# A change to a kernel

A Trainium2 kernel in raw Bass. Each change is traced through the code before it is run; then its result is given, and at the end why.

## The kernel

This version passes the check below. Parts that the changes do not touch are left out, as marked.

~~~python
import concourse.bass as bass
from concourse import mybir
from contextlib import ExitStack
import numpy as np
def relative_bucket_runs(distances, buckets, max_distance):
    exact = buckets // 2
    n = np.arange(1, distances, dtype=np.int32)
    large = exact + (np.log(n.astype(np.float32) / np.float32(exact))
                     / np.float32(np.log(max_distance / exact)) * np.float32(buckets - exact)).astype(np.int32)
    bucket = np.where(n < exact, n, np.minimum(large, buckets - 1))
    runs = []
    for d, k in zip(n.tolist(), bucket.tolist()):
# ... lines 13 to 17 left out
class Chain:
    def __init__(self, eng, sem, wait_apart):
        self.wait_apart = wait_apart
        self.eng, self.sem, self.base, self.n, self.loops = eng, sem, 0, 0, []
# ... lines 22 to 29 left out
    def enter(self, trip, steps):
        self.loops.append((self.base, self.n, steps))
        self.base, self.n = trip * steps + (self.base + self.n), 0
    def leave(self, trips):
        base, n, steps = self.loops.pop()
        assert self.n == steps, (self.n, steps)
        self.base, self.n = base, n + trips * steps
def early_fusion_kernel(nc, x, txt, tok_W1, tok_b1, tok_W2, tok_b2, ln1_w, Wq, Wk, Wv, rel_bias, scale, Wo,
# ... lines 38 to 40 left out
    B, C, IMG, _ = x.shape
    TXT, D = txt.shape[1], txt.shape[2]
    PS = 16
    GP = IMG // PS
    NP_ = GP * GP
    S = NP_ + TXT
    T = S // 2
    LASTP = NP_ - T
    N = B * S
    PAIRS = B // 2
    NT = 4
    W = NT * T
    NTILES = N // T
    H = scale.shape[0]
    HD = D // H
    HV = HD + 1
    HP = 64
    NBUCK = rel_bias.shape[0]
    KC = D // 128
    HID = W1.shape[1]
    MC = HID // 128
    NE = Wr.shape[1]
    CAP = max(4, -(-2 * N // NE))
    GROUPS = CAP // W
    SLOTC = CAP // T
    R = 128 // NE
    GT = NTILES // R
    SEG = GT * T
    KROW = C * PS
    HALF = PS // 2
# ... lines 71 to 73 left out
    LT = NTILES // GROUPS
    SAFE = 75.0
    assert CAP == GROUPS * W and T <= 128 and LASTP > 0 and NTILES == R * GT and SLOTC == 32
    xd = nc.dram_tensor("xn_rows", (N, XW), F32)
# ... lines 78 to 81 left out
    with ctx:
        def sb(name, shape, dt=F32, stack=ctx):
            return stack.enter_context(nc.sbuf_tensor(name, shape, dt))
        def sem(name):
            return ctx.enter_context(nc.semaphore(name))
        logits = sb("logits", [T, NTILES, NE])
# ... lines 88 to 103 left out
        def s1(name, shape, dt=F32):
            return sb(name, shape, dt, p1)
        w1t = s1("w1t", [2 * KROW, HALF, D])
        w2t = s1("w2t", [128, KC, D])
        b1t = s1("b1t", [128, KC])
        b2t = s1("b2t", [T, D])
        wqkv = s1("wqkv", [128, KC, 3 * D])
        wo = s1("wo", [128, KC, D])
        w1m = s1("w1m", [128, KC, HID])
        w2m = s1("w2m", [128, MC, D])
        wr = s1("wr", [128, KC, NE])
# ... lines 115 to 123 left out
        img = [s1(f"img{b}", [2 * KROW, GP * IMG]) for b in range(2)]
        hid = s1("hid", [128, KC, 2 * NP_])
        h0 = s1("h0", [T, NT, D])
        xa = s1("xa", [T, NT, D])
        xs = s1("xs", [T, NT, D])
        xsT = s1("xsT", [128, KC, W])
# ... lines 130 to 134 left out
        qkT = s1("qkT", [128, H // 2, 2, W], F16)
        v1 = s1("v1", [T, NT, H, HV])
        p0 = [s1(f"p0_{k}", [T, 2, QW]) for k in range(2)]
        pm = [s1(f"pm_{k}", [T, 2, QW]) for k in range(2)]
        nwt = s1("nwt", [T, NT * 2 * H])
        ident_h = s1("ident_h", [T, T], F16)
# ... lines 141 to 147 stand in the diff
        xn2 = s1("xn2", [T, NT, D])
        st = s1("st", [T, NT, 6])
        mv1 = s1("mv1", [T, NT, 2])
        mv2 = s1("mv2", [T, NT, 2])
        lt = s1("lt", [T, 6, NT])
# ... lines 153 to 196 left out
        SC = [pb(f"SC{k}", [128, 2, 512]) for k in range(2)]
        Y = [pb(f"Y{k}", [128, 512]) for k in range(2)]
        weights_in, consts_in = sem("weights_in"), sem("consts_in")
        pool_consts = sem("pool_consts")
        zrow_ready, rows_out, toeplitz_in = sem("zrow_ready"), sem("rows_out"), sem("toeplitz_in")
        table_diff, table_exp, setup_done = sem("table_diff"), sem("table_exp"), sem("setup_done")
        img_in = [sem(f"img_in{b}") for b in range(2)]
        text_in = sem("text_in")
        filled = [sem(f"filled{k}") for k in range(2)]
        evacuated = [sem(f"evacuated{k}") for k in range(2)]
        ln1_stats, ln1_scales, xs_done = sem("ln1_stats"), sem("ln1_scales"), sem("xs_done")
# ... lines 208 to 213 stand in the diff
        dve_step, pool_step = sem("dve_step"), sem("pool_step")
        exps_done, score_ready, score_stored = sem("exps_done"), sem("score_ready"), sem("score_stored")
        shifted = sem("shifted")
        scoreT_filled, counts_ready, counts_summed = sem("scoreT_filled"), sem("counts_ready"), sem("counts_summed")
        offs_ready, offs_summed, pos_ready, posT_filled, pos_copied = (
            sem("offs_ready"), sem("offs_summed"), sem("pos_ready"), sem("posT_filled"), sem("pos_copied"))
        phase2_init = sem("phase2_init")
        onehot_ready, onehot_used, list_filled, list_done = (
            sem("onehot_ready"), sem("onehot_used"), sem("list_filled"), sem("list_done"))
        idx_ready = sem("idx_ready")
        gathered = [sem(f"gathered{k}") for k in range(2)]
        scattered = [sem(f"scattered{k}") for k in range(2)]
        expert_in = [sem(f"expert_in{k}") for k in range(2)]
        fb2_in = sem("fb2_in")
        filled2 = [sem(f"filled2_{k}") for k in range(4)]
# ... lines 229 to 264 stand in the diff
        X2T_AT, ROUTER_AT = 8, 10
        NG = H
        def pe_block(part, key, ins):
            ins.then_inc(filled[part.bank(*key)], 1)
        def pe_transposes(part, key, src):
            part.wait_free(pe, *key)
# ... lines 271 to 290 stand in the diff
                at = b * NP_ + half * T
                for m in range(KC):
                    last = pe.matmul(part.g("tok2", b)[0:n, half * D:(half + 1) * D], hid[:, m, at:at + n],
                                     w2t[:, m, :], start=m == 0, stop=m == KC - 1)
            pe_block(part, ("tok2", b), last)
# ... lines 296 to 316 left out
        def pe_qkT(part, j, c):
# ... lines 318 to 322 left out
            dst = part.g(*key)[:, 0:W].bitcast(F16)
# ... lines 324 to 329 left out
        def pe_scores(part, j, g, first):
# ... lines 331 to 335 left out
            for hh in range(2):
                lo = HP * hh
                rows = slice(lo, lo + HP)
                o = b * S
                dst = SC[g % 2]
# ... lines 341 to 363 left out
        def pe_w1(part, m):
            if m == 0:
                for c in range(KC):
                    part.wait_evacuated(pe, "y2T", c)
            part.wait_free(pe, "w1", m)
            for c in range(KC):
# ... lines 370 to 387 stand in the diff
                pe_scores(part, j, g, first)
                pe_qkT(part, j, g + 2)
            for g in range(NG):
                if g + 2 < NG:
# ... lines 392 to 401 stand in the diff
            for c in range(KC):
                pe_transposes(part, ("yT", c), lambda t: yn[:, t, c * 128:(c + 1) * 128])
        def pe_wo(part, j):
            for c in range(KC):
                part.wait_evacuated(pe, "yT", c)
            for b in range(2):
                part.wait_free(pe, "wo", b)
                for half in range(2):
                    t = 2 * b + half
                    for c in range(KC):
                        last = pe.matmul(part.g("wo", b)[0:T, half * D:(half + 1) * D], yT[:, c, t * T:(t + 1) * T],
                                         wo[:, c, :], start=c == 0, stop=c == KC - 1)
                pe_block(part, ("wo", b), last)
        def pe_y2T(part, j):
            for b in range(2):
# ... lines 417 to 437 stand in the diff
        NBLK = len(BLK)
        assert NBLK % 4 == 0
        def bank2(key):
# ... lines 441 to 443 left out
        def wait_evacuated2(eng, n, key):
            eng.wait_ge(evacuated2[bank2(key)], count2(n, key) + 1)
        def wait_free2(eng, n, key):
            eng.wait_ge(evacuated2[bank2(key)], n * (NBLK // 4) + ((2 + BLK[key]) // 4 + 1))
# ... lines 448 to 451 left out
        def _(sp):
            for half in range(2):
                for c in range(C):
                    src = tok_W1[c * PS * PS:(c + 1) * PS * PS, :].rearrange("(y x) d -> y x d", x=PS)
                    lo = half * KROW + c * PS
# ... lines 457 to 461 left out
            sp.dma_start(b2t[:, :], tok_b2.partition_broadcast(T)).then_inc(weights_in, 16)
            def load_images(j):
                for b in range(2):
                    for half in range(2):
                        for c in range(C):
                            lo = half * KROW + c * PS
                            src = x[2 * j + b] if isinstance(j, int) else x[bass.ds(2 * j + b, 1)].rearrange("o c y x -> (o c) y x")
                            src = src[c].rearrange("(g r) x -> r g x", r=PS)
                            n = IMG - half * HALF
# ... lines 471 to 481 stand in the diff
                sp.wait_ge(xn2_done, j + 2)
                dst = xd[bass.ds(j * W, W), 0:D] if not isinstance(j, int) else xd[j * W:(j + 1) * W, 0:D]
                sp.dma_start(dst.rearrange("(t p) d -> p t d", p=T), xn2[:, :, :]).then_inc(xn2_stored, 16)
            load_images(0)
            load_text(0)
            sp.wait_ge(zrow_ready, 1)
            pitch = 2 * S - 1 + T
            sp.dma_start(bass.AP(zrow_d, 0, [[T * pitch, H], [pitch + 1, T], [1, 2 * S - 1]]),
# ... lines 490 to 494 left out
            for k in range(2):
                h = k * (H // 2)
                m = mtmp[k][:, 0:H // 2 * QW].rearrange("p (h q) -> p h q", q=QW)
                sp.dma_start(bias_t[:, h:h + H // 2, 0:S], toep(h, S)).then_inc(toeplitz_in, 16)
                sp.dma_start(bias_t[:, h:h + H // 2, S:QW], toep(h, T)).then_inc(toeplitz_in, 16)
                sp.dma_start(m[:, :, 0:S], mx(h, 0, S)).then_inc(toeplitz_in, 16)
                sp.dma_start(m[:, :, S:QW], mx(h, T, T)).then_inc(toeplitz_in, 16)
# ... lines 502 to 523 stand in the diff
                sp.dma_start(we2[e][:, :, :], fW2[e].rearrange("(c p) n -> p c n", p=128)).then_inc(expert_in[e], 16)
            sp.dma_start(fb2b[:, :, :], fb2.partition_broadcast(T)).then_inc(fb2_in, 16)
            sp.wait_ge(score_ready, 1)
            sp.dma_start(xd[:, D:XW].rearrange("(t p) e -> p t e", p=T), score[:, :, :]).then_inc(score_stored, 16)
            for e in range(2, NE):
                n = (e - 2) * GROUPS + GROUPS - 1
                sp.wait_ge(filled2[bank2(("w2", 1))], count2(n, ("w2", 1)))
                sp.dma_start(we1[e % 2][:, :, :], fW1[e].rearrange("(c p) n -> p c n", p=128)).then_inc(expert_in[e % 2], 16)
                sp.dma_start(we2[e % 2][:, :, :], fW2[e].rearrange("(c p) n -> p c n", p=128)).then_inc(expert_in[e % 2], 16)
            sp.wait_ge(h1_stored, 16 * (PAIRS + 1))
            sp.wait_ge(xn2_stored, 16 * (PAIRS + 1))
            sp.wait_ge(score_stored, 16)
        @block.tensor
        def _(eng):
# ... lines 538 to 560 stand in the diff
                pe_w1(part, EARLY)
# ... lines 562 to 577 stand in the diff
                last = pe.transpose(SC[1][:, g // 4, (g % 4) * T:(g % 4 + 1) * T], by_group[:, g, :],
                                    ident[0:T, 0:T])
            last.then_inc(scoreT_filled, 1)
            with eng.Fori(0, 30) as k:
# ... lines 582 to 659 left out
        def act_evacuate(part, key, dst, cols=W):
            part.wait_filled(act, *key)
            act.copy(dst, part.g(*key)[0:dst.shape[0], 0:cols]).then_inc(evacuated[part.bank(*key)], 1)
        @block.scalar
        def _(eng):
            with nc.allow_non_contiguous_dma(reason="small vectors of weights"):
# ... lines 666 to 670 left out
                act.dma_start(b1t[:, :], tok_b1.rearrange("(c p) -> p c", p=128)).then_inc(consts_in, 16)
                for e in range(NE):
                    act.dma_start(fb1c[:, e, :], fb1[e].rearrange("(m p) -> p m", p=128)).then_inc(consts_in, 16)
            def qkT_evacuate(eng, part, c):
# ... lines 675 to 684 stand in the diff
            def queries_keys(part, j):
                if part.kind != "first":
                    act.wait_ge(qk_normed, j)
                for t in range(NT):
                    act_evacuate(part, ("qk", t), qkraw[:, t, :], 2 * D)
            def high_parts(j):
                for t in range(NT):
# ... lines 692 to 698 stand in the diff
                    if not (first and g < 2):
                        act.wait_ge(probs_done, NG * j + (g - 1))
# ... lines 701 to 708 stand in the diff
                    for half in range(2):
                        t = 2 * b + half
                        last = act.activation(junk[:, t, :], y2[:, t, :], ACT.Square, scale=D ** -0.5,
                                              accum_out=ss2[:, t:t + 1])
                last.then_inc(y2_sums, 1)
            def y2_transposed(part):
                for c in range(KC):
                    act_evacuate(part, ("y2T", c), yT[:, c, :])
            def relu(part, ms):
                for m in ms:
                    part.wait_filled(act, "w1", m)
                    act.activation(hT[:, m, :], part.g("w1", m)[:, 0:W], ACT.Relu).then_inc(evacuated[part.bank("w1", m)], 1)
# ... lines 721 to 744 stand in the diff
                xs_transposed(part)
                relu(part, [EARLY])
# ... lines 747 to 759 stand in the diff
            act.copy(xgT[:, 0, :], G2[0][:, 0:W]).then_inc(evacuated2[0], 1)
            with eng.Fori(0, NE) as e:
                with eng.Fori(0, GROUPS) as g:
                    n = e * GROUPS + g
                    for m in range(MC):
                        key = ("w1", m)
                        act.wait_ge(filled2[bank2(key)], count2(n, key))
                        bias = fb1c[:, :, :].rearrange("p e m -> p (e m)")[:, bass.ds(e * MC + m, 1)]
                        act.activation(hTe[:, m, :], G2[bank2(key)][:, 0:W], ACT.Gelu,
                                       bias=bias).then_inc(evacuated2[bank2(key)], 1)
# ... lines 770 to 774 left out
        def _(eng):
            chain = Chain(dve, dve_step, lambda: wait_apart(dve))
# ... lines 777 to 819 left out
            def evacuate(part, key, dst, cols=W):
                part.wait_filled(dve, *key)
                dve.tensor_copy(dst, part.g(*key)[0:dst.shape[0], 0:cols]).then_inc(evacuated[part.bank(*key)], 1)
            def stats(src, mv, done):
                for t in range(NT):
                    last = dve.bn_stats(st[:, t, :], src[:, t, :])
                step(last, apart=True)
                for t in range(NT):
                    last = dve.bn_aggr(mv[:, t, :], st[:, t, :])
# ... lines 829 to 835 stand in the diff
                    dve.tensor_tensor(h0[0:LASTP, 2 * b + 1, :], part.g("tok2", b)[0:LASTP, D:2 * D],
                                      b2t[0:LASTP, :], ALU.add).then_inc(evacuated[part.bank("tok2", b)], 1)
                for b in range(2):
                    part.wait_evacuated(dve, "tok2", b)
                dve.wait_ge(text_in, 16 * (j + 1))
                stats(h0, mv1, ln1_stats)
            def front_b(part, j):
                dve.wait_ge(ln1_scales, j + 1)
                for t in range(NT):
                    last = dve.tensor_scalar(xs[:, t, :], h0[:, t, :], mv1[:, t, 0:1], lt[:, 5, t:t + 1],
# ... lines 846 to 853 stand in the diff
                    step(dve.tensor_tensor(sqb[:, :], qkraw[:, t, :], qkraw[:, t, :], ALU.mult))
                    return dve.reduce_sum(ss[:, t, :], sqb[:, :].rearrange("p (h d) -> p h d", d=HD), AX.X)
                def values(b):
                    part.wait_filled(dve, "v", b)
                    src = part.g("v", b)[0:T, :].rearrange("p (t h d) -> p t h d", t=2, d=HD)
                    dve.tensor_copy(v1[:, 2 * b:2 * b + 2, :, 0:HD], src).then_inc(evacuated[part.bank("v", b)], 1)
# ... lines 860 to 890 left out
            def normalise_outputs(j, b):
# ... lines 892 to 896 left out
                for half in range(2):
                    y = Y[half][0:T, 0:H * HV].rearrange("p (h d) -> p h d", d=HV)
                    dst = yn[:, 2 * b + half, :].rearrange("p (h d) -> p h d", d=HD)
# ... lines 900 to 902 left out
            def relu(part, ms):
                for m in ms:
                    part.wait_filled(dve, "w1", m)
                    dve.tensor_scalar(hT[:, m, :], part.g("w1", m)[:, 0:W], 0.0, None,
                                      ALU.max).then_inc(evacuated[part.bank("w1", m)], 1)
            def mlp_out(part, j, b):
                dve.wait_ge(r2_done, j + 1)
                dve.wait_ge(hy_done, 2 * (j + 1))
                part.wait_filled(dve, "w2", b)
                for half in range(2):
                    t = 2 * b + half
                    last = dve.scalar_tensor_tensor(hy[:, t, :], part.g("w2", b)[0:T, half * D:(half + 1) * D],
# ... lines 915 to 922 stand in the diff
                dve.wait_ge(xn2_stored, 16 * (j + 1))
                for t in range(NT):
                    last = dve.tensor_scalar(xn2[:, t, :], hy[:, t, :], mv2[:, t, 0:1], rstd2[:, t:t + 1],
# ... lines 926 to 943 stand in the diff
                    dve.wait_ge(exp_done, NG * j + (g + 1))
                    if not (first and g < 2):
                        dve.wait_ge(pv_done, NG * j + (g - 1))
                    dve.tensor_tensor(pm[g % 2][:, :, :], p0[g % 2][:, :, :], bias_t[:, 2 * pair:2 * pair + 2, :],
                                      ALU.mult).then_inc(probs_done, 1)
                    if g % 2 == 0 and g + 3 < H // 2:
# ... lines 950 to 956 stand in the diff
                normalise_outputs(j, 1)
            part = Part("first", 0)
# ... lines 959 to 976 stand in the diff
            relu(part, range(4, MC))
            mlp_out(part, j, 0)
# ... lines 979 to 986 stand in the diff
            dve.wait_ge(phase2_init, 1)
            dve.tensor_tensor(score[:, :, :], logits[:, :, :], smax[:, :].unsqueeze(2).to_broadcast([T, NTILES, NE]),
                              ALU.subtract).then_inc(shifted, 1)
            dve.memset(bitv[:, :], float(1 << 29))
            dve.memset(thr[:, :], 0)
            dve.memset(slot_a[:, NE, :], 0.0)
            dve.memset(slot_b[:, NE, :], -1.0)
# ... lines 994 to 1036 left out
            for k in range(2):
                src = SC[1][0:T, k, :].rearrange("p (g r e) -> p g r e", g=GT // 2, e=NE)
                dst = posi[:, :, :].rearrange("p (r g) e -> p g r e", g=GT)[:, k * (GT // 2):(k + 1) * (GT // 2)]
# ... lines 1040 to 1047 left out
            def onehots(k, n, tile_at, wait=True):
# ... lines 1049 to 1052 left out
                ts = iota_b[:, bass.ds(tile_at, LT)].unsqueeze(2).to_broadcast([T, LT, SLOTC])
# ... lines 1054 to 1058 left out
            def close_list(e):
                dve.wait_ge(onehot_used, (e + 1) * GROUPS)
                step(dve.tensor_scalar(idx_t[:, :], Y[0][0:T, SLOTC:2 * SLOTC], float(T), None, ALU.mult))
                dst = idx_all[:, bass.ds(e * SLOTC, SLOTC)]
# ... lines 1063 to 1069 left out
            def group(e, half_n, k, q, last_of_expert):
# ... lines 1071 to 1077 left out
                for b in range(2):
                    key = ("w2", b)
                    dve.wait_ge(filled2[bank2(key)], count2(n, key))
                    bias = fb2b[:, :, :].rearrange("p e d -> p (e d)")[:, bass.ds(e * D, D)]
# ... lines 1082 to 1104 left out
        def _(eng):
            chain = Chain(pool, pool_step, lambda: wait_apart(pool))
# ... lines 1107 to 1125 left out
            def first_norm(j):
# ... lines 1127 to 1130 left out
                step(pool.tensor_tensor(lt[:, 2, :], lt[:, 2, :], mv1[:, :, 1], ALU.mult))
                step(pool.tensor_tensor(lt[:, 3, :], lt[:, 2, :], rms_eps[:, 0:NT], ALU.add))
                step(rsqrt(lt[:, 4, :], lt[:, 3, :], NT))
                pool.tensor_tensor(lt[:, 5, :], lt[:, 4, :], lt[:, 1, :], ALU.mult).then_inc(ln1_scales, 1)
            def residuals(part, j):
                pool.wait_ge(h1_stored, 16 * (j + 1))
                pool.wait_ge(xn2_done, j + 1)
# ... lines 1138 to 1144 stand in the diff
                rsqrt(r2[:, :], ss2[:, :], NT).then_inc(r2_done, 1)
            def second_norm(j):
                pool.wait_ge(ln2_stats, j + 1)
                step(pool.tensor_tensor(rstd2[:, :], mv2[:, :, 1], ln_eps[:, 0:NT], ALU.add))
                rsqrt(rstd2[:, :], rstd2[:, :], NT).then_inc(ln2_scales, 1)
            def high_parts_again(j):
                for t in range(NT):
                    scaled = NT * j + (t + 1)
                    if not isinstance(scaled, int):
                        scaled = pool.snap(pool.to_reg(scaled))
                        wait_apart(pool)
                    pool.wait_ge(qk_scaled, scaled)
                    for s, at in ((0, 2 * HD), (H, HD)):
                        src = qkraw[:, t, s * HD:(s + H) * HD].rearrange("p (h d) -> p h d", d=HD)
# ... lines 1159 to 1173 stand in the diff
            def gather(n, k):
                step(pool.tensor_copy(idx_cur[k][:, :], idx_all[:, bass.ds(n * NT, NT)]), apart=True)
                for t in range(NT):
                    pool.indirect_dma_start(
                        out=xg[k][:, t, :], out_offset=None, in_=xd[:, :],
                        in_offset=bass.IndirectOffsetOnAxis(ap=idx_cur[k][:, t:t + 1], axis=0)).then_inc(gathered[k], 16)
# ... lines 1180 to 1251 left out
~~~

## The check

Each version is built for the chip and then run in the instruction-level simulator with its race detector on. The run must end, and the outputs must be finite and agree with the reference within bounds. A version can fail by a data race, a semaphore race, a deadlock, NaN or inf, wrong values, a read of memory that it has not written, or a refusal by the build. The simulator fills memory that was never written with NaN and refuses most reads of bytes that still belong to an earlier tile. The race detector takes semaphore waits and drains, with what follows from them, as order. Queue order serves between TensorE's matmuls and transposes, except in the row-tile case below; on another engine it does not order a compute instruction's write after an earlier compute instruction's read, whatever the distance. It also counts as data races, when nothing orders them, two engines on one PSUM bank and 32-partition quadrant, reads included; two matmuls from different row tiles of one tiling mode into one bank and quadrant; and two Pool instructions in which different Q7 cores both read or both write the same 16 partitions, the cores being counted from each operand's start partition. A wait on an engine's compute instruction covers its earlier compute instructions. Most reads of SBUF or PSUM bytes last written under another tensor's name are refused, padding included.

## Change 1, to the kernel above

~~~diff
--- before.py
+++ after.py
@@ -141,7 +141,8 @@
         yrec = s1("yrec", [T, 2, H])
         yn = s1("yn", [T, NT, D])
         yT = s1("yT", [128, KC, W])
-        y2 = s1("y2", [T, NT, D])
+        y2 = yn
+        h0_copy = s1("h0_copy", [T, NT, D])
         hy = s1("hy", [T, NT, D])
         junk = s1("junk", [T, NT, D], BF16)
         hT = s1("hT", [128, MC, W])
@@ -208,6 +209,7 @@
         qk_scaled, qk_high, qk_copied, qk_normed = sem("qk_scaled"), sem("qk_high"), sem("qk_copied"), sem("qk_normed")
         scores_done, exp_done, probs_done, pv_done, y_normed = (
             sem("scores_done"), sem("exp_done"), sem("probs_done"), sem("pv_done"), sem("y_normed"))
+        h0_kept, xa_done = sem("h0_kept"), sem("xa_done")
         hy_done, y2_sums, r2_done = sem("hy_done"), sem("y2_sums"), sem("r2_done")
         ln2_stats, ln2_scales, xn2_done = sem("ln2_stats"), sem("ln2_scales"), sem("xn2_done")
         h1_stored, xn2_stored = sem("h1_stored"), sem("xn2_stored")
@@ -229,36 +231,53 @@
         evacuated2 = [sem(f"evacuated2_{k}") for k in range(4)]
         contrib_done = sem("contrib_done")
         QKV = [("qk", 0), ("qk", 1), ("v", 0), ("qk", 2), ("qk", 3), ("v", 1)]
-        QKT = [("qkT", c) for c in range(H // 2)]
-        ROUTER = [("x2T", 0), ("x2T", 1), ("rt", 0), ("rt", 1)]
-        EARLY = 4
+        BANKED = {
+            "front": ([("xsT", 1)], [("xsT", 0)]),
+            "qkv": ([("qk", 0), ("v", 0), ("qk", 3)], [("qk", 1), ("qk", 2), ("v", 1)]),
+            "qkT": ([("qkT", 1), ("qkT", 3)], [("qkT", 0), ("qkT", 2)] + [("qkT", c) for c in range(4, H // 2)]),
+            "after": ([("yT", 1), ("wo", 0), ("y2T", 0)], [("yT", 0), ("wo", 1), ("y2T", 1)]),
+            "router": [("x2T", 0), ("x2T", 1), ("rt", 0)],
+        }
+        EARLY = 3
+        w1_blocks = lambda k, lo, hi: [("w1", m) for m in range(lo, hi) if m % 2 == k]
+        body = (
+            [("tok2", 0)] + BANKED["after"][0] + w1_blocks(0, 0, EARLY) + BANKED["front"][0] + BANKED["qkv"][0]
+            + w1_blocks(0, EARLY, MC) + [("w2", 0)] + BANKED["qkT"][0] + [("w2", 1)] + BANKED["router"],
+            [("yT", 0), ("tok2", 1)] + BANKED["after"][1][1:] + w1_blocks(1, 0, EARLY) + BANKED["front"][1]
+            + w1_blocks(1, EARLY, EARLY + 1) + BANKED["qkv"][1] + w1_blocks(1, EARLY + 1, MC) + BANKED["qkT"][1],
+        )
         ORDER = {
-            "first": [("tok1", 0), ("tok1", 1), ("tok2", 0), ("tok2", 1), ("xsT", 0), ("xsT", 1)] + QKV + QKT,
-            "body": [("tok1", 0), ("yT", 0), ("yT", 1), ("tok1", 1), ("wo", 0), ("wo", 1), ("tok2", 0),
-                     ("y2T", 0), ("y2T", 1), ("tok2", 1)] + [("w1", m) for m in range(EARLY)]
-                    + [("xsT", 0), ("xsT", 1), ("w1", EARLY)] + QKV + [("w1", m) for m in range(EARLY + 1, MC)]
-                    + [("w2", 0), ("w2", 1)] + QKT + ROUTER,
-            "last": [("yT", 0), ("yT", 1), ("wo", 0), ("wo", 1), ("y2T", 0), ("y2T", 1)]
-                    + [("w1", m) for m in range(MC)] + [("w2", 0), ("w2", 1)] + ROUTER,
+            "first": ([("tok1", 0), ("tok2", 0)] + BANKED["front"][0] + BANKED["qkv"][0] + BANKED["qkT"][0] + [("next", 1)],
+                      [("tok1", 1), ("tok2", 1)] + BANKED["front"][1] + BANKED["qkv"][1] + BANKED["qkT"][1] + [("next", 0)]),
+            "body": (body[0] + [("next", 1)], body[1] + [("next", 0)]),
+            "final": body,
+            "last": (BANKED["after"][0] + w1_blocks(0, 0, MC) + [("w2", 0), ("w2", 1)] + BANKED["router"],
+                     BANKED["after"][1] + w1_blocks(1, 0, MC)),
         }
-        nf, nb = len(ORDER["first"]), len(ORDER["body"])
-        assert nf % 2 == 0 and nb % 2 == 0
         class Part:
             def __init__(self, kind, i):
                 self.kind, self.i, self.order = kind, i, ORDER[kind]
-                self.base = 0 if kind == "first" else nf // 2 + (i - 1) * (nb // 2)
+                count = lambda k: [len(blocks) for blocks in ORDER[k]]
+                if kind == "first":
+                    self.base = [0, 0]
+                elif kind == "last":
+                    self.base = [f + (PAIRS - 2) * b + e for f, b, e in zip(count("first"), count("body"), count("final"))]
+                else:
+                    self.base = [f + (i - 1) * b for f, b in zip(count("first"), count("body"))]
             def bank(self, *key):
-                return self.order.index(key) % 2
+                return 0 if key in self.order[0] else 1
             def count(self, *key):
-                return self.base + (self.order.index(key) // 2 + 1)
+                k = self.bank(*key)
+                return self.base[k] + (self.order[k].index(key) + 1)
             def wait_filled(self, eng, *key):
                 eng.wait_ge(filled[self.bank(*key)], self.count(*key))
             def wait_evacuated(self, eng, *key):
                 eng.wait_ge(evacuated[self.bank(*key)], self.count(*key))
             def wait_free(self, eng, *key):
-                n = self.order.index(key)
-                if self.kind != "first" or n >= 2:
-                    eng.wait_ge(evacuated[n % 2], self.base + n // 2)
+                k = self.bank(*key)
+                n = self.order[k].index(key)
+                if self.kind != "first" or n >= 1:
+                    eng.wait_ge(evacuated[k], self.base[k] + n)
             def g(self, *key):
                 return G[self.bank(*key)]
         pe = nc.tensor
@@ -271,20 +290,24 @@
             for t in range(NT):
                 last = pe.transpose(part.g(*key)[:, t * T:(t + 1) * T], src(t), ident[0:T, 0:T])
             pe_block(part, key, last)
-        def pe_tok1(part, j, m):
-            if m == 0:
-                for b in range(2):
-                    pe.wait_ge(img_in[b], 16 * 2 * C * (j + 1))
-            part.wait_free(pe, "tok1", m)
-            for b in range(2):
-                for q in range(HALF):
-                    last = pe.matmul(part.g("tok1", m)[:, b * NP_:(b + 1) * NP_], w1t[:, q, m * 128:(m + 1) * 128],
-                                     img[b][:, q:q + PS * (NP_ - 1) + 1:PS], start=q == 0, stop=q == HALF - 1)
-            pe_block(part, ("tok1", m), last)
+        def pe_tok1(part, key, steps):
+            m = key[1]
+            if steps[0] == 0:
+                part.wait_free(pe, *key)
+            for step_ in steps:
+                b, q = step_ // HALF, step_ % HALF
+                last = pe.matmul(part.g(*key)[:, b * NP_:(b + 1) * NP_], w1t[:, q, m * 128:(m + 1) * 128],
+                                 img[b][:, q:q + PS * (NP_ - 1) + 1:PS], start=q == 0, stop=q == HALF - 1)
+            if steps[-1] == 2 * HALF - 1:
+                pe_block(part, key, last)
         def pe_tok2(part, j, b):
             if b == 0:
-                for m in range(KC):
-                    part.wait_evacuated(pe, "tok1", m)
+                if part.kind == "first":
+                    for m in range(KC):
+                        part.wait_evacuated(pe, "tok1", m)
+                else:
+                    for k in range(2):
+                        pe.wait_ge(evacuated[k], part.base[k])
             part.wait_free(pe, "tok2", b)
             for half in range(2):
                 n = T if half == 0 else LASTP
@@ -370,18 +393,25 @@
                 last = pe.matmul(part.g("w1", m)[:, 0:W], w1m[:, c, m * 128:(m + 1) * 128], yT[:, c, :],
                                  start=c == 0, stop=c == KC - 1)
             pe_block(part, ("w1", m), last)
-        def pe_w2(part):
-            for m in range(MC - 2, MC):
-                part.wait_evacuated(pe, "w1", m)
-            for b in range(2):
+        def pe_w2(part, b, quarters=range(4)):
+            if b == 0:
+                for m in range(MC - 2, MC):
+                    part.wait_evacuated(pe, "w1", m)
+            if quarters[0] == 0:
                 part.wait_free(pe, "w2", b)
-                for half in range(2):
-                    t = 2 * b + half
-                    for m in range(MC):
-                        last = pe.matmul(part.g("w2", b)[0:T, half * D:(half + 1) * D], hT[:, m, t * T:(t + 1) * T],
-                                         w2m[:, m, :], start=m == 0, stop=m == MC - 1)
+            for q in quarters:
+                half = q // 2
+                t = 2 * b + half
+                for m in range(MC // 2 * (q % 2), MC // 2 * (q % 2 + 1)):
+                    last = pe.matmul(part.g("w2", b)[0:T, half * D:(half + 1) * D], hT[:, m, t * T:(t + 1) * T],
+                                     w2m[:, m, :], start=m == 0, stop=m == MC - 1)
+            if quarters[-1] == 3:
                 pe_block(part, ("w2", b), last)
-        def pe_attention(part, j, first):
+        NEXT_AT = {4 + n: (0, range(lo, hi)) for n, (lo, hi) in enumerate(
+            ((0, 3), (3, 6), (6, 9), (9, 12), (12, 14), (14, 16)))}
+        NEXT_AT.update({12 + n: (1, range(4 * n, 4 * n + 4)) for n in range(4)})
+        def pe_attention(part, j):
+            first = part.kind == "first"
             for g in range(2):
                 pe_qkT(part, j, g)
             for g in range(2):
@@ -392,10 +422,19 @@
                     pe_scores(part, j, g + 2, first)
                 if g + 4 < H // 2:
                     pe_qkT(part, j, g + 4)
-                if not first and g == X2T_AT:
-                    pe_x2T(part, j - 1)
-                if not first and g == ROUTER_AT:
-                    pe_router(part, j - 1)
+                if not first:
+                    if g < 4:
+                        pe_w2(part, 1, [g])
+                    if X2T_AT <= g < X2T_AT + KC:
+                        pe_x2T(part, j - 1, g - X2T_AT)
+                    if g == ROUTER_AT:
+                        pe_router(part, j - 1)
+                if part.kind != "final" and g in NEXT_AT:
+                    m, steps = NEXT_AT[g]
+                    if g == 4:
+                        for b in range(2):
+                            pe.wait_ge(img_in[b], 16 * 2 * C * (j + 2))
+                    pe_tok1(part, ("next", m), steps)
                 pe_pv(part, j, g, first)
         def pe_yT(part, j):
             pe.wait_ge(y_normed, 2 * (j + 1))
@@ -417,21 +456,18 @@
                 part.wait_evacuated(pe, "wo", b)
             for c in range(KC):
                 pe_transposes(part, ("y2T", c), lambda t: y2[:, t, c * 128:(c + 1) * 128])
-        def pe_x2T(part, j):
-            pe.wait_ge(xn2_done, j + 2)
-            for c in range(KC):
-                pe_transposes(part, ("x2T", c), lambda t: xn2[:, t, c * 128:(c + 1) * 128])
+        def pe_x2T(part, j, c):
+            if c == 0:
+                pe.wait_ge(xn2_done, j + 2)
+            pe_transposes(part, ("x2T", c), lambda t: xn2[:, t, c * 128:(c + 1) * 128])
         def pe_router(part, j):
-            for c in range(KC):
-                part.wait_evacuated(pe, "x2T", c)
-            for b in range(2):
-                part.wait_free(pe, "rt", b)
-                for half in range(2):
-                    t = 2 * b + half
-                    for c in range(KC):
-                        last = pe.matmul(part.g("rt", b)[0:T, half * NE:(half + 1) * NE], xsT[:, c, t * T:(t + 1) * T],
-                                         wr[:, c, :], start=c == 0, stop=c == KC - 1)
-                pe_block(part, ("rt", b), last)
+            part.wait_evacuated(pe, "x2T", KC - 1)
+            part.wait_free(pe, "rt", 0)
+            for t in range(NT):
+                for c in range(KC):
+                    last = pe.matmul(part.g("rt", 0)[0:T, t * NE:(t + 1) * NE], xsT[:, c, t * T:(t + 1) * T],
+                                     wr[:, c, :], start=c == 0, stop=c == KC - 1)
+            pe_block(part, ("rt", 0), last)
         G2 = [G[0], G[1], SC[0][:, 0, :], SC[0][:, 1, :]]
         BLK = {**{("w1", m): m for m in range(MC)}, ("xT", 0): MC, ("xT", 1): MC + 1, ("w2", 0): MC + 2,
                ("w2", 1): MC + 3}
@@ -471,11 +507,13 @@
                             dst = img[b][lo:lo + PS, :].rearrange("p (g x) -> p g x", x=IMG)
                             sp.dma_start(dst[:, :, 0:n], src[:, :, half * HALF:]).then_inc(img_in[b], 16)
             def load_text(j):
+                if not (isinstance(j, int) and j == 0):
+                    sp.wait_ge(h0_kept, j)
+                    sp.wait_ge(xa_done, j)
                 src = txt[2 * j:2 * j + 2] if isinstance(j, int) else txt[bass.ds(2 * j, 2)]
                 sp.dma_start(h0[LASTP:T, 1:NT:2, :], src.rearrange("b s d -> s b d")).then_inc(text_in, 16)
             def store_h1(part, j):
-                for b in range(2):
-                    part.wait_evacuated(sp, "w2", b)
+                part.wait_evacuated(sp, "w2", 1)
                 dst = out_rows[bass.ds(j * W, W)] if not isinstance(j, int) else out_rows[j * W:(j + 1) * W]
                 sp.dma_start(dst.rearrange("(t p) d -> p t d", p=T), hy[:, :, :]).then_inc(h1_stored, 16)
             def store_xn2(j):
@@ -502,22 +540,20 @@
             first = Part("first", 0)
             first.wait_filled(sp, "tok1", 1)
             load_images(1)
-            with sp.Fori(1, PAIRS - 1) as i:
+            load_text(1)
+            first.wait_filled(sp, "next", 1)
+            load_images(2)
+            with sp.Fori(1, PAIRS - 2) as i:
                 part = Part("body", i)
-                sp.wait_ge(hy_done, 2 * i)
-                load_text(i)
-                part.wait_filled(sp, "tok1", 1)
-                load_images(i + 1)
+                load_text(i + 1)
                 store_h1(part, i - 1)
                 store_xn2(i - 1)
-            i = PAIRS - 1
-            part = Part("body", i)
-            sp.wait_ge(hy_done, 2 * i)
-            load_text(i)
-            store_h1(part, i - 1)
-            store_xn2(i - 1)
-            store_h1(Part("last", PAIRS), PAIRS - 1)
-            store_xn2(PAIRS - 1)
+                part.wait_filled(sp, "next", 1)
+                load_images(i + 2)
+            load_text(PAIRS - 1)
+            for i, kind in ((PAIRS - 2, "body"), (PAIRS - 1, "final"), (PAIRS, "last")):
+                store_h1(Part(kind, i), i - 1)
+                store_xn2(i - 1)
             sp.wait_ge(phase2_init, 1)
             for e in range(2):
                 sp.dma_start(we1[e][:, :, :], fW1[e].rearrange("(c p) n -> p c n", p=128)).then_inc(expert_in[e], 16)
@@ -538,23 +574,22 @@
             pe.wait_ge(weights_in, 16 * 15)
             pe.wait_ge(pool_consts, 6)
             part = Part("first", 0)
+            for b in range(2):
+                pe.wait_ge(img_in[b], 16 * 2 * C)
             for m in range(KC):
-                pe_tok1(part, 0, m)
+                pe_tok1(part, ("tok1", m), range(2 * HALF))
             for b in range(2):
                 pe_tok2(part, 0, b)
             pe.wait_ge(setup_done, 1)
             pe_xsT(part, 0)
             pe_qkv(part, 0)
-            pe_attention(part, 0, True)
-            with eng.Fori(1, PAIRS) as i:
-                part = Part("body", i)
-                pe_tok1(part, i, 0)
+            pe_attention(part, 0)
+            def iteration(part, i):
+                pe_tok2(part, i, 0)
                 pe_yT(part, i - 1)
-                pe_tok1(part, i, 1)
+                pe_tok2(part, i, 1)
                 pe_wo(part, i - 1)
-                pe_tok2(part, i, 0)
                 pe_y2T(part, i - 1)
-                pe_tok2(part, i, 1)
                 for m in range(EARLY):
                     pe_w1(part, m)
                 pe_xsT(part, i)
@@ -562,16 +597,21 @@
                 pe_qkv(part, i)
                 for m in range(EARLY + 1, MC):
                     pe_w1(part, m)
-                pe_w2(part)
-                pe_attention(part, i, False)
+                pe_w2(part, 0)
+                pe_attention(part, i)
+            with eng.Fori(1, PAIRS - 1) as i:
+                iteration(Part("body", i), i)
+            iteration(Part("final", PAIRS - 1), PAIRS - 1)
             part = Part("last", PAIRS)
             pe_yT(part, PAIRS - 1)
             pe_wo(part, PAIRS - 1)
             pe_y2T(part, PAIRS - 1)
             for m in range(MC):
                 pe_w1(part, m)
-            pe_w2(part)
-            pe_x2T(part, PAIRS - 1)
+            for b in range(2):
+                pe_w2(part, b)
+            for c in range(KC):
+                pe_x2T(part, PAIRS - 1, c)
             pe_router(part, PAIRS - 1)
             pe.wait_ge(score_ready, 2)
             for g in range(GT):
@@ -675,10 +715,10 @@
                 part.wait_filled(eng, "qkT", c)
                 eng.copy(qkT[:, c, :, :].rearrange("p s w -> p (s w)"),
                          part.g("qkT", c)[:, 0:W].bitcast(F16)).then_inc(evacuated[part.bank("qkT", c)], 1)
-            def silu(part, m):
-                part.wait_filled(act, "tok1", m)
-                act.activation(hid[:, m, :], part.g("tok1", m)[:, 0:2 * NP_], ACT.Silu,
-                               bias=b1t[:, m:m + 1]).then_inc(evacuated[part.bank("tok1", m)], 1)
+            def silu(part, key):
+                part.wait_filled(act, *key)
+                act.activation(hid[:, key[1], :], part.g(*key)[:, 0:2 * NP_], ACT.Silu,
+                               bias=b1t[:, key[1]:key[1] + 1]).then_inc(evacuated[part.bank(*key)], 1)
             def xs_transposed(part):
                 for c in range(KC):
                     act_evacuate(part, ("xsT", c), xsT[:, c, :])
@@ -692,7 +732,8 @@
                     act.wait_ge(qk_scaled, NT * j + (t + 1))
                     src = qkraw[:, t, :].rearrange("p (h d) -> p h d", d=HD)
                     act.copy(qkp[:, t, :, 0:HD], src).then_inc(qk_high, 1)
-            def exps(part, j, first):
+            def exps(part, j):
+                first = part.kind == "first"
                 qkT_evacuate(act, part, 0)
                 for g in range(NG):
                     act.wait_ge(scores_done, NG * j + (g + 1))
@@ -701,8 +742,11 @@
                     act.activation(p0[g % 2][:, :, :], SC[g % 2][0:T, :, 0:QW], ACT.Exp).then_inc(exp_done, 1)
                     if g % 2 == 0 and g + 2 < H // 2:
                         qkT_evacuate(act, part, g + 2)
-                    if not first and g == X2T_AT + 2:
-                        x2_transposed(part)
+                    if not first and X2T_AT + 2 <= g < X2T_AT + 2 + KC:
+                        x2_transposed(part, g - X2T_AT - 2)
+                if part.kind != "final":
+                    for m in range(KC):
+                        silu(part, ("next", m))
             def squares(part):
                 for b in range(2):
                     part.wait_evacuated(act, "wo", b)
@@ -721,24 +765,20 @@
             def yT_evacuate(part):
                 for c in range(KC):
                     act_evacuate(part, ("yT", c), yT[:, c, :])
-            def x2_transposed(part):
-                for c in range(KC):
-                    act_evacuate(part, ("x2T", c), xsT[:, c, :])
+            def x2_transposed(part, c):
+                act_evacuate(part, ("x2T", c), xsT[:, c, :])
             act.wait_ge(consts_in, 16 * (6 + NE))
             act.wait_ge(table_diff, 1)
             act.activation(bias_t[:, :, :], bias_t[:, :, :], ACT.Exp).then_inc(table_exp, 1)
             part = Part("first", 0)
             for m in range(KC):
-                silu(part, m)
+                silu(part, ("tok1", m))
             xs_transposed(part)
             queries_keys(part, 0)
             high_parts(0)
-            exps(part, 0, True)
-            with eng.Fori(1, PAIRS) as i:
-                part = Part("body", i)
-                silu(part, 0)
+            exps(part, 0)
+            def iteration(part, i):
                 yT_evacuate(part)
-                silu(part, 1)
                 y2_transposed(part)
                 squares(part)
                 relu(part, range(EARLY))
@@ -747,13 +787,17 @@
                 queries_keys(part, i)
                 relu(part, range(EARLY + 1, MC))
                 high_parts(i)
-                exps(part, i, False)
+                exps(part, i)
+            with eng.Fori(1, PAIRS - 1) as i:
+                iteration(Part("body", i), i)
+            iteration(Part("final", PAIRS - 1), PAIRS - 1)
             part = Part("last", PAIRS)
             yT_evacuate(part)
             y2_transposed(part)
             squares(part)
             relu(part, range(4))
-            x2_transposed(part)
+            for c in range(KC):
+                x2_transposed(part, c)
             act.wait_ge(shifted, 1)
             act.activation(score[:, :, :], score[:, :, :], ACT.Exp).then_inc(exps_done, 1)
             act.wait_ge(filled2[0], 1)
@@ -829,7 +873,7 @@
                 last.then_inc(done, 1)
             def front_a(part, j, first):
                 if not first:
-                    dve.wait_ge(hy_done, 2 * j)
+                    dve.wait_ge(h0_kept, j)
                 for b in range(2):
                     part.wait_filled(dve, "tok2", b)
                     dve.tensor_tensor(h0[:, 2 * b, :], part.g("tok2", b)[0:T, 0:D], b2t[:, :], ALU.add)
@@ -846,8 +890,9 @@
                                              ALU.subtract, ALU.mult)
                 last.then_inc(xs_done, 1)
                 for t in range(NT):
-                    dve.tensor_scalar(xa[:, t, :], h0[:, t, :], mv1[:, t, 0:1], lt[:, 1, t:t + 1],
-                                      ALU.subtract, ALU.mult)
+                    last = dve.tensor_scalar(xa[:, t, :], h0[:, t, :], mv1[:, t, 0:1], lt[:, 1, t:t + 1],
+                                             ALU.subtract, ALU.mult)
+                last.then_inc(xa_done, 1)
             def qk_norm(part, j):
                 def sums(t):
                     part.wait_evacuated(dve, "qk", t)
@@ -915,8 +960,7 @@
                                                     r2[:, t:t + 1], hy[:, t, :], ALU.mult, ALU.add)
                 last.then_inc(evacuated[part.bank("w2", b)], 1)
                 if b == 1:
-                    for bb in range(2):
-                        part.wait_evacuated(dve, "w2", bb)
+                    part.wait_evacuated(dve, "w2", b)
                     stats(hy, mv2, ln2_stats)
             def second_norm(part, j):
                 dve.wait_ge(ln2_scales, j + 1)
@@ -926,18 +970,18 @@
                                              ALU.subtract, ALU.mult)
                 last.then_inc(xn2_done, 1)
             def router_out(part, j):
-                for b in range(2):
-                    part.wait_filled(dve, "rt", b)
-                    at = NT * j + 2 * b
-                    dst = logits[:, at:at + 2, :] if isinstance(j, int) else logits[:, bass.ds(at, 2), :]
-                    dve.tensor_copy(dst, part.g("rt", b)[0:T, 0:2 * NE].rearrange(
-                        "p (t e) -> p t e", e=NE)).then_inc(evacuated[part.bank("rt", b)], 1)
+                part.wait_filled(dve, "rt", 0)
+                at = NT * j
+                dst = logits[:, at:at + NT, :] if isinstance(j, int) else logits[:, bass.ds(at, NT), :]
+                dve.tensor_copy(dst, part.g("rt", 0)[0:T, 0:NT * NE].rearrange(
+                    "p (t e) -> p t e", e=NE)).then_inc(evacuated[part.bank("rt", 0)], 1)
             def tail(part, j):
                 for b in range(2):
                     part.wait_filled(dve, "wo", b)
                     dve.tensor_tensor(y2[:, 2 * b:2 * b + 2, :], part.g("wo", b)[0:T, :].rearrange("p (t d) -> p t d", d=D),
                                       xa[:, 2 * b:2 * b + 2, :], ALU.add).then_inc(evacuated[part.bank("wo", b)], 1)
-            def masked_probs(part, j, first):
+            def masked_probs(part, j):
+                first = part.kind == "first"
                 qkT_evacuate(part, 1)
                 for g in range(NG):
                     pair = g % (H // 2)
@@ -950,7 +994,9 @@
                         qkT_evacuate(part, g + 3)
                     if g == NG // 2:
                         normalise_outputs(j, 0)
-                    if not first and g == X2T_AT - 3:
+                    if not first and g == 5:
+                        mlp_out(part, j - 1, 1)
+                    if not first and g == X2T_AT - 1:
                         second_norm(part, j - 1)
                     if not first and g == ROUTER_AT + 2:
                         router_out(part, j - 1)
@@ -959,18 +1005,19 @@
             front_a(part, 0, True)
             front_b(part, 0)
             qk_norm(part, 0)
-            masked_probs(part, 0, True)
-            with eng.Fori(1, PAIRS) as i:
-                chain.enter(i - 1, 25)
-                part = Part("body", i)
+            masked_probs(part, 0)
+            def iteration(part, i):
+                front_a(part, i, False)
                 tail(part, i - 1)
-                front_a(part, i, False)
                 front_b(part, i)
                 qk_norm(part, i)
-                for b in range(2):
-                    mlp_out(part, i - 1, b)
-                masked_probs(part, i, False)
-            chain.leave(PAIRS - 1)
+                mlp_out(part, i - 1, 0)
+                masked_probs(part, i)
+            with eng.Fori(1, PAIRS - 1) as i:
+                chain.enter(i - 1, 25)
+                iteration(Part("body", i), i)
+            chain.leave(PAIRS - 2)
+            iteration(Part("final", PAIRS - 1), PAIRS - 1)
             j = PAIRS - 1
             part = Part("last", PAIRS)
             tail(part, j)
@@ -979,8 +1026,7 @@
             mlp_out(part, j, 1)
             second_norm(part, j)
             router_out(part, j)
-            for b in range(2):
-                part.wait_evacuated(dve, "rt", b)
+            part.wait_evacuated(dve, "rt", 0)
             dve.wait_ge(h1_stored, 16 * (PAIRS + 1))
             dve.wait_ge(xn2_stored, 16 * (PAIRS + 1))
             dve.reduce_max(smax[:, :], logits[:, :, :], AX.X).then_inc(phase2_init, 1)
@@ -1138,7 +1184,9 @@
                 for b in range(2):
                     part.wait_evacuated(pool, "wo", b)
                     ts = slice(2 * b, 2 * b + 2)
-                    pool.tensor_tensor(hy[:, ts, :], y2[:, ts, :], h0[:, ts, :], ALU.add).then_inc(hy_done, 1)
+                    pool.tensor_tensor(hy[:, ts, :], y2[:, ts, :], h0_copy[:, ts, :], ALU.add).then_inc(hy_done, 1)
+            def keep_h0(j):
+                pool.tensor_copy(h0_copy[:, :, :], h0[:, :, :]).then_inc(h0_kept, 1)
             def second_rms(j):
                 pool.wait_ge(y2_sums, j + 1)
                 step(pool.tensor_tensor(ss2[:, :], ss2[:, :], rms_eps[:, 0:NT], ALU.add))
@@ -1159,15 +1207,20 @@
                         last = pool.tensor_copy(qkp[:, t, s:s + H, at:at + HD], src)
                 last.then_inc(qk_copied, 1)
             first_norm(0)
+            keep_h0(0)
             high_parts_again(0)
-            with eng.Fori(1, PAIRS) as i:
-                chain.enter(i - 1, 8)
-                residuals(Part("body", i), i - 1)
+            def iteration(part, i):
                 first_norm(i)
+                residuals(part, i - 1)
                 second_rms(i - 1)
+                keep_h0(i)
                 high_parts_again(i)
                 second_norm(i - 1)
-            chain.leave(PAIRS - 1)
+            with eng.Fori(1, PAIRS - 1) as i:
+                chain.enter(i - 1, 8)
+                iteration(Part("body", i), i)
+            chain.leave(PAIRS - 2)
+            iteration(Part("final", PAIRS - 1), PAIRS - 1)
             residuals(Part("last", PAIRS), PAIRS - 1)
             second_rms(PAIRS - 1)
             second_norm(PAIRS - 1)
~~~

### Trace

1. Hunks in order.
- `y2 = yn` aliases two buffers; new `h0_copy`.
- New semaphores `h0_kept`, `xa_done`.
- `ORDER` becomes per-bank lists, new kind "final", `EARLY = 3`.
- `pe_tok1` in steps; `pe_tok2` waits on `part.base[k]`.
- `pe_w2` split; w2 1 and "next" move into `pe_attention`, where x2T and the router already were.
- Router becomes one block `("rt", 0)`.
- `load_text` waits on `h0_kept`, `xa_done`; `store_h1` waits on w2 1 only; SP loop reordered.
- PE, ACT, DVE, Pool loops get `iteration` and a peeled last trip.
- DVE: `front_a` before `tail`; `mlp_out` 1 at g=5, `second_norm` at g=7.
- Pool: `keep_h0`, `residuals` reads `h0_copy`.

2. Sizes. IMG is not printed. `part.g("tok1", m)[:, 0:2*NP_]` must fit 512 fp32. `W = 4T` must also fit, so T ≤ 128. QKT reaches c = H//2−1 and `NEXT_AT` reaches g=15, so NG = H is taken as 16; KC = 2, D = 256. `h0_copy` takes the bytes freed by `y2`: no growth.

3. PE order per bank against the lists, body. MC assumed 8.
Bank 0 issue: tok2 0, yT1, wo0, y2T0, w1 0, w1 2, xsT1, qk0, v0, qk3, w1 4, w1 6, w2 0, qkT1, qkT3, w2 1 (g=0..3), x2T0 (g=8), x2T1 (g=9), rt0 (g=10), next1 (g=12..15). This equals `body[0] + [("next", 1)]`.
Bank 1 issue: yT0, tok2 1, wo1, y2T1, w1 1, xsT0, w1 3, qk1, qk2, v1, w1 5, w1 7, qkT0, qkT2, qkT4..7 (g=0..3), next0 (g=4..9). This equals `body[1] + [("next", 0)]`. Each block waits for the previous evacuation of its bank, and an open group keeps its bank alone: w2 1 while qkT4..7 use bank 1, next0 while x2T uses bank 0. "last": bank 0 yT1, wo0, y2T0, w1 even, w2 0, w2 1, router; matches.

4. Counts across parts. "final" omits both "next" blocks and `part.kind != "final"` skips them on PE and ACT; the base of "last" is first + (PAIRS−2)·body + final. `pe_tok2` waits `evacuated[k] >= base[k]`, which covers both `silu(("next", m))` writes of `hid`. Each evacuation needs its fill, which needs the previous evacuation, so increments per bank stay serial.

5. Deadlock in attention? ACT evacuates qkT g+2 at even g below 6, DVE qkT g+3. PE at g=1 fills qkT5 after ACT evacuated qkT4 (after exp 2, whose scores were issued at g=0). qkT6 at PE g=2 needs DVE's qkT5 evacuation at DVE g=2: exp 2 done, `pv_done` ≥ g−1 = 1, pv0 issued. qkT7 at PE g=3 needs ACT's qkT6 after exp 4; scores 4 is issued at PE g=2, and exp 4 needs `probs_done` ≥ 3, which is prob 2. Fine. next0 at g=4 needs DVE's qkT7 at DVE g=4: exp 4, `pv_done` ≥ 3, pv2 issued. Fine. `mlp_out` 1 at DVE g=5 then gives `ln2_stats`; Pool `second_norm(i-1)`; DVE g=7 gives `xn2_done`; PE g=8 x2T0. x2T1 at PE g=9 needs ACT's evacuation at ACT g=10: scores 10 issued at PE g=8, `probs_done` ≥ 9 is prob 8, needing `pv_done` ≥ 7; pv6 issued. The router at PE g=10 needs the evacuation at ACT g=11: scores 11 issued at g=9, prob 9 needs pv7; issued. next1 at PE g=12 needs `router_out` at DVE g=12: exp 12, `pv_done` ≥ 11, pv10 issued. No cycle.

6. SP order. `load_images(1)`, `load_text(1)` (waits `h0_kept` ≥ 1, `xa_done` ≥ 1, both from pair 0's front), PE g=4 waits `img_in ≥ 32C·(j+2)` = second load for j=0. Images j+2 load after next1 is filled, the last reader of `img`. The loop loads up to pair PAIRS−1, consumed in body PAIRS−2. Text loads 0..PAIRS−1 are all present. `img_in` loads never overlap, as each waits on PE reading the former; `text_in` load j waits `xa_done` ≥ j, which follows the wait on load j−1.

7. `h0`. Readers of pair j−1: stats, `front_b`, `keep_h0`. The text DMA waits on both. DVE `front_a(j)` waits `h0_kept` ≥ j. Against its own earlier reads in `front_b(j-1)`: `step`s in `qk_norm` and waits on `evacuated` are DVE self-waits after those reads; the `Chain` wait lines are left out. `keep_h0(j)` reads after `first_norm(j)`, whose wait on `ln1_stats` is in left-out lines; stats followed the `text_in` wait.

8. `h0_copy`. `keep_h0(0)` writes it before the first read. `residuals(i-1)` reads it on Pool: is the write `keep_h0(i-1)` ordered before? Between them stand the `step`s of `first_norm(i)`, waits on later Pool instructions, which cover earlier ones. Independently: `ln1_stats(i)` follows DVE's wait on `h0_kept` ≥ i. The overwrite `keep_h0(i)` follows `second_rms(i-1)`, which has `step(pool.tensor_tensor(ss2...))` after the residual reads. Closed.
Neighbour: `rsqrt(r2, ss2)` and `keep_h0` share no bytes, both start at partition 0. `keep_h0` reads `h0` and writes from partition 0 alike, so cores agree.

9. `y2 = yn`. `tail` writes after wo filled, which followed yT evacuation, hence the PE transposes of `yn`; and `y_normed` was waited by PE, ordering DVE's earlier writes. The next write is `normalise_outputs(i, 0)` at DVE g=8, against readers of `y2(i-1)`: PE y2T (earlier than scores on PE, covered by `exp_done`), ACT `squares` (earlier than the exps on ACT, covered by `exp_done`), Pool `residuals` (`mlp_out` waits `hy_done ≥ 2(j+1)`). Same tensor name, so no foreign-name read.

10. `xa`, `lt`, `mv1`. `tail(i-1)` reads `xa`, `front_b(i)` overwrites it, both on DVE. Previously `front_a` with `wait_evacuated(dve, "tok2")` stood between them; now `tail` is directly followed by `front_b`. Is the write after read ordered? `front_b` waits only `ln1_scales ≥ i+1`. On Pool, `first_norm(i)` now runs before `residuals`, and depends on `ln1_stats(i)` from `front_a(i)`, which precedes `tail` on DVE. So that wait carries nothing about `tail`. The printed body of `front_b` is the wait, the `xs` loop with `then_inc(xs_done)`, then the `xa` loop: no `step`, no wait on `evacuated` of wo, no drain. The listing and the diff context together show these lines contiguous from `dve.wait_ge(ln1_scales` to `xa_done`. Queue order on DVE does not order a write after an earlier read under the check. At i=1: `tensor_tensor(y2[:, 0:2], wo0, xa[:, 0:2])` reads, then `tensor_scalar(xa[:, 0, :], ...)` writes, with only the `ln1_scales` ≥ 2 wait between. That chain is `front_a(1)` → stats → Pool, all before `tail` in DVE order. The pair is unordered on every schedule.

11. Remaining. `mv1` and `lt` rewrites follow the self-waits on tok2 evacuation. `xsT` rewrite by x2T follows qkv via `scores_done`; the next xsT copy follows the router through PE order and `filled`. `hid` rewrite follows tok2 through next's fill. `stats(hy)` waits on w2 1, which on DVE covers w2 0. `st` reuse sits behind self-waits. The chain count 25 is unchanged, as steps were only moved.

12. Weighing. Banks, counts and waits agree, and no cycle appears. The one fault is the write of `xa` in `front_b(1)` against the reads in `tail(0)`, which lost its covering self-wait when `front_a` and `first_norm` moved ahead. It arises in the first body trip, so the forecast is a data race.

Verdict before the run: it fails with a data race (chance of passing: 10 in 100).

### Result

The version failed with a data race.

~~~text
RaceCondition: Single-core race (core 0)
WRITE(xa) without proper synchronization with prior op READ(xa) which is DVE instruction #162, but this WRITE is only synchronized with DVE instructions through #161.
Prior Instruction I-3366 : DVE TensorTensor wait:S[filled0]>=R[DVE_tmp_3363] out=[dt.float32@yn_set:[[1024, 114], [1, 512]]] in=[dt.float32@G0_set:[[512, 114], [1, 512]], dt.float32@xa_set:[[1024, 114], [1, 512]]] op=AluOpType.add  update:S[evacuated0]++1
Current Instruction I-3376 : DVE TensorScalarPtr out=[dt.float32@xa_set:[[1024, 114], [1, 256]]] in=[dt.float32@h0_set:[[1024, 114], [1, 256]], dt.float32@mv1_set:[[8, 114], [1, 1]], dt.float32@lt_set+4:[[24, 114], [1, 1]]] op0=AluOpType.subtract reverse0=False op1=AluOpType.mult reverse1=False apply_transpose=False is_tensor_scalar_addr=False is_scalar_tensor_tensor=False is_tensor_tensor_scan=False negate_second_output=False 
~~~

## Trying a fix

Step 10 found this fault. DVE instruction #162 is `tail`'s wo 0 addition, reading `xa` and `G0` with `update:S[evacuated0]`; the current instruction is the first `xa` write of `front_b`, synchronized only through #161. Waits on both wo evacuations between the two calls must restore that order.

~~~diff
--- before.py
+++ after.py
@@ -1010,4 +1010,6 @@
                 front_a(part, i, False)
                 tail(part, i - 1)
+                for b in range(2):
+                    part.wait_evacuated(dve, "wo", b)
                 front_b(part, i)
                 qk_norm(part, i)
~~~

Each wait counts its own bank's wo increment, so both halves of `xa` are read before `front_b` writes. DVE has already issued both increments, so no deadlock follows. The next evacuation in each bank is y2T, filled only after PE saw wo evacuated, so the counts stay ordered. No step or byte is added. The remaining risk is a fault hidden in later trips, the peeled final trip or the left-out second phase. Chance of passing: 81 in 100.

The patched version passed the check.

The run confirms that two self-waits on VectorE order the `xa` reads of `tail` before the `xa` writes, and that no further fault showed in the simulator; the patched version was not run on a chip. This cures the fault that the check reported. The waits stand before all of `front_b`, so the `xs` writes, which do not touch `xa`, are held too. By the check's rule that a wait on an engine's compute instruction covers its earlier compute instructions, the wait on `wo` 1 alone would cover both reads. The change is otherwise kept whole.

## Why change 1 failed

The deciding rule is the check's own: off TensorE, queue order does not order a compute instruction's write after an earlier compute instruction's read.

Before the change `front_a` stood between `tail` and `front_b`. Its `dve.wait_ge(hy_done, 2 * j)` and its waits on the `tok2` evacuations both covered `tail`.

Likely only the checker objects (not run on a chip). Five VectorE instructions lie between this read and write. The Trainium skill, "PSUM — Partial Sum Buffer", calls that queue strict FIFO. Its page "VectorE: DVE Perf Modes" gives a measurement of read-after-write, which one intervening instruction cures; that measurement is not one of write-after-read.

The trace in hindsight. Step 10 decided it. One phrase there is false: "with only the `ln1_scales` ≥ 2 wait between". `part.wait_filled(dve, "wo", 1)` also stands between, but on VectorE it leads back only to the `tok2` 1 evacuation, before `tail`. Step 2 inferred D = 256, which the message confirms (row 1024 = 4·256). H = 16 in step 2 and MC = 8 in step 3 were guesses. Steps 7, 8 and 11 rested on left-out `Chain` or `first_norm` lines. The patched version differs from the failing one only by the added waits, so its pass settles those doubts for the simulator.

To carry over. When raw Bass phases on one engine other than TensorE are reordered, list each buffer that one phase reads and a later one overwrites. Where the read is a compute instruction's, follow each wait between them back to its source, and check that one leads back to the reading instruction or a later compute instruction of that engine, or that an explicit drain stands between them.
